# A change to a kernel

A Trainium2 kernel in raw Bass. Each change is traced through the code before it is run; then its result is given, and at the end why.

## The inputs

From the reference program:

~~~python
kernel_name = 'mk_decoder_preln_d1_seqx_r8_b2b85b'
~~~

The reference program's inputs, by name, type and shape:

~~~text
x: float32 [32, 56, 256]
ctx_2048: float32 [32, 1500, 256]
mask_BxS2_ik0: int32 [32, 1500]
L0_attn_W_kvd: float32 [256, 64]
L0_attn_b_kvd: float32 [64]
L0_attn_W_ku: float32 [64, 2048]
L0_attn_b_ku: float32 [2048]
L0_attn_W_vu: float32 [64, 2048]
L0_attn_b_vu: float32 [2048]
L0_attn_W_kr: float32 [64, 1024]
L0_attn_b_kr: float32 [1024]
L0_attn_W_qd: float32 [256, 192]
L0_attn_b_qd: float32 [192]
L0_attn_W_qu: float32 [192, 2048]
L0_attn_b_qu: float32 [2048]
L0_attn_W_qr: float32 [192, 1024]
L0_attn_b_qr: float32 [1024]
L0_attn_W_o: float32 [2048, 256]
L0_attn_b_o: float32 [256]
L0_xattn_Wq: float32 [256, 256]
L0_xattn_bq: float32 [256]
L0_xattn_Wk: float32 [256, 256]
L0_xattn_bk: float32 [256]
L0_xattn_Wv: float32 [256, 256]
L0_xattn_bv: float32 [256]
L0_xattn_Wo: float32 [256, 256]
L0_xattn_bo: float32 [256]
L0_xattn_ln_gamma: float32 [256]
L0_xattn_ln_beta: float32 [256]
L0_xattn_residual_scale: float32 []
L0_ffn_w_gating: float32 [2, 256, 1024]
L0_ffn_w_linear: float32 [1024, 256]
~~~

## The kernel

This version passes the check below. Parts that the changes do not touch are left out, as marked.

~~~python
from contextlib import ExitStack
import numpy as np
import concourse.bass as bass
from concourse import mybir
F32 = mybir.dt.float32
F32R = mybir.dt.float32r
BF16 = mybir.dt.bfloat16
FP8 = mybir.dt.float8e4
I32 = mybir.dt.int32
ACT = mybir.ActivationFunctionType
ALU = mybir.AluOpType
AX_X = mybir.AxisListType.X
P = 128
B, S, H = 32, 56, 256
KT = H // P
PAIRS = B // 2
T = 2 * S
SUP = 4
PPS = PAIRS // SUP
N = PPS * T
# ... lines 21 to 26 left out
ROUNDS = PAIRS // PPR
# ... lines 28 to 39 left out
PR = 4
# ... lines 41 to 45 left out
FT = F // P
FP8_MAX = 240.0
WCH = 1024
WSTART = 3
def build(nc, d, out):
    with ExitStack() as ctx:
        banks = ctx.enter_context(nc.psum_tensor("banks", [P, 8, 512], F32))
        bank = [banks[:, i, :] for i in range(8)]
        X = ctx.enter_context(nc.sbuf_tensor("X", [T, PAIRS, H], F32))
        ident = ctx.enter_context(nc.sbuf_tensor("ident", [P, P], F32))
        MV2 = ctx.enter_context(nc.sbuf_tensor("MV2", [T, PAIRS, 2], F32))
        latent_attention(nc, d, (bank, X, (MV2,), ident, banks))
        MV3 = ctx.enter_context(nc.sbuf_tensor("MV3", [T, PAIRS, 2], F32))
        WG8 = ctx.enter_context(nc.sbuf_tensor("WG8", [P, 2 * KT * F], BF16))
        WL8 = ctx.enter_context(nc.sbuf_tensor("WL8", [P, FT * H], BF16))
        mem = (bank, X, (MV2, MV3, WG8, WL8), ident, banks)
        cross_attention(nc, d, mem)
        feed_forward(nc, d, mem, out)
def tools(nc, stack, tag):
    def sb(name, shape, dt=F32):
        return stack.enter_context(nc.sbuf_tensor(f"{tag}_{name}", shape, dt))
    def sem(name):
        return stack.enter_context(nc.semaphore(f"{tag}_{name}"))
    return sb, sem
def norm_buffers(sb, sem, name):
    return dict(
        stats=sb(f"{name}_stats", [T, PAIRS, 6]), mv=sb(f"{name}_mv", [T, PAIRS, 2]),
        var=sb(f"{name}_var", [T, PAIRS]), sd=sb(f"{name}_sd", [T, PAIRS]), rstd=sb(f"{name}_rstd", [T, PAIRS]),
# ... lines 74 to 76 left out
def norm_vector(nc, dve, n, rows):
    for g in range(PAIRS):
        nc.vector.bn_stats(n["stats"][:, g, :], rows[:, g, :]).then_inc(n["stats_done"], 1)
    for g in range(PAIRS):
        dve.wait_ge(n["stats_done"], g + 1)
        nc.vector.bn_aggr(n["mv"][:, g, :], n["stats"][:, g, :]).then_inc(n["aggregated"], 1)
    dve.wait_ge(n["aggregated"], PAIRS)
    norm_scales(nc, dve, n)
def norm_scales(nc, dve, n):
    nc.vector.tensor_scalar(n["var"][:, :], n["mv"][:, :, 1], EPS, None, ALU.add).then_inc(n["var_ready"], 1)
# ... lines 87 to 92 left out
def normalize(nc, n, out, rows, g):
    return nc.vector.tensor_scalar(out, rows[:, g, :], n["mv"][:, g, 0:1], n["rstd"][:, g:g + 1],
                                   ALU.subtract, ALU.mult)
def transpose_rows(nc, pe, XN, ident, bank, xn_ready, bank_read, turned):
    n = 0
    for s in range(SUP):
        pe.wait_ge(xn_ready, PPS * (s + 1))
        for kt in range(KT):
            if n >= 4:
                pe.wait_ge(bank_read, n - 3)
            for p in range(PPS):
                mm = nc.tensor.transpose(bank[n % 4][:, p * T:(p + 1) * T],
                                         XN[:, s * PPS + p, kt * P:(kt + 1) * P], ident[0:T, 0:T])
# ... lines 106 to 112 left out
def latent_attention(nc, d, mem):
    bank, X, ffm, ident, banks = mem
# ... lines 115 to 137 left out
def fold_weights(nc, d, mem, la):
    bank, X, ffm, ident, banks = mem
    XT, WD, bD, Aq, AqS, U, BQ, CC, WKR, WKS, BKR, BQS, BKS, WVO, OB, COS, SIN, MASK = la
    ATTN_LOADS = 21
    with ExitStack() as stack:
# ... lines 143 to 154 left out
        XN = sb("XN", [T, PAIRS, H])
# ... lines 156 to 161 left out
        zeroed, ones_ready, prod_ready, bvb_ready = sem("zeroed"), sem("ones_ready"), sem("prod_ready"), sem("bvb_ready")
# ... lines 163 to 176 left out
        with nc.Block() as block:
            @block.sync
            def _(sp):
                sp.dma_start(X[:, :, :], d["x"].rearrange("(g t) h -> t g h", t=T)).then_inc(x_in, 16)
# ... lines 181 to 210 left out
            def _(pool):
# ... lines 212 to 214 left out
                nc.gpsimd.tensor_tensor(PROD[:, :], BQU[:, :], KUA[:, :, KVC], ALU.mult).then_inc(prod_ready, 1)
# ... lines 216 to 218 left out
            def _(dve):
                dve.wait_ge(x_in, 16)
                norm_vector(nc, dve, n1, X)
                for g in range(PAIRS):
                    normalize(nc, n1, XN[:, g, :], X, g).then_inc(xn_ready, 1)
# ... lines 224 to 232 left out
                for i in range(2):
                    dve.wait_ge(high_ready, i + 1)
                    nc.vector.tensor_tensor(Aq[1][i][:, :, :], AW[i][:, :, :], Aq[0][i][:, :, :], ALU.subtract).then_inc(low_ready, 1)
                dve.wait_ge(high_ready, 3)
                nc.vector.tensor_tensor(WKR[1][:, :], KRW[:, :], WKR[0][:, :], ALU.subtract).then_inc(low_ready, 1)
# ... lines 238 to 240 left out
                nc.vector.tensor_tensor(OB[:, :], bank[7][0:T, 0:H], BO[:, :], ALU.add).then_inc(small_read, 1)
# ... lines 242 to 265 left out
            def _(pe):
# ... lines 267 to 282 left out
                pe.wait_ge(prod_ready, 1)
# ... lines 284 to 299 left out
def latent_loop(nc, mem, la):
    bank, X, ffm, ident, banks = mem
# ... lines 302 to 313 left out
    with ExitStack() as stack:
# ... lines 315 to 363 left out
        with nc.Block() as block:
            @block.tensor
            def _(pe):
                def split_products(dst, first_rows, stacked, k):
                    if first_rows is not None:
                        for a, c in ((0, 0), (0, 1), (1, 0)):
                            nc.tensor.matmul(dst, first_rows(a), CP[c][:, :], start=(a == c), stop=False)
                    for a in range(2):
                        mm = nc.tensor.matmul(dst, stacked(a), CS[:, k, :], start=(first_rows is None and a == 0), stop=(a == 1))
# ... lines 373 to 528 left out
            def _(dve):
                def cosines(r, k, kind, dst, rows, bias):
                    at = place(k, kind)
                    dve.wait_ge(tile_done, r * READS + at - 1)
                    return nc.vector.scalar_tensor_tensor(out=seqs(dst), in0=seqs(bank[at % 4][rows, 0:NR]), scalar=bias[rows, :],
                                                          in1=by_seq(COS, rows), op0=ALU.add, op1=ALU.mult)
                def sines(r, k, kind, dst, bias):
                    at = place(k, kind)
                    dve.wait_ge(tile_done, r * READS + at - 1)
                    nc.vector.scalar_tensor_tensor(out=seqs(dst), in0=seqs(bank[at % 4][:, 0:NR]), scalar=bias[:, k:k + 1],
                                                   in1=by_seq(SIN, slice(0, P)), op0=ALU.add, op1=ALU.mult).then_inc(tile_read, 1)
                def mask(u):
                    dve.wait_ge(s_done, u + 1)
                    nc.vector.tensor_tensor(SC[u % 2][:, :, :], heads(bank[S_BANK][0:T, 0:4 * T]),
                                            MASK[:, :].unsqueeze(1).to_broadcast([T, 4, T]), ALU.add).then_inc(s_masked, 1)
# ... lines 544 to 550 left out
                def full_maximum(u):
                    dve.wait_ge(max_ready, u + 1)
                    nc.vector.tensor_tensor(MC[u % 2][:, :], MX[u % 2][:, :], constants(CQ, u), ALU.add).then_inc(mc_ready, 1)
                def exp_offset(u):
                    dve.wait_ge(mc_ready, u + 1)
                    nc.vector.scalar_tensor_tensor(out=NM[u % 2][:, :], in0=MC[u % 2][:, :], scalar=-A_SCALE,
                                                   in1=constants(CQS, u), op0=ALU.mult, op1=ALU.add).then_inc(nmax_ready, 1)
# ... lines 558 to 564 left out
                def residual(pair):
                    p = pair % 2
                    dve.wait_ge(o_done, pair + 1)
                    nc.vector.tensor_tensor(TO[p][:, :], bank[O_BANK][0:T, 0:H], OB[:, :], ALU.add).then_inc(o_read, 1)
                    dve.wait_ge(o_read, pair + 1)
                    nc.vector.tensor_tensor(X[:, pair, :], X[:, pair, :], TO[p][:, :], ALU.add).then_inc(x_added, 1)
                def norm_stats(pair):
                    dve.wait_ge(x_added, pair + 1)
                    nc.vector.bn_stats(NS[:, :], X[:, pair, :]).then_inc(n2_stats, 1)
# ... lines 574 to 576 left out
                for r, k, u, project in steps(5):
                    if project and k == 0:
                        dve.wait_ge(c_read, r * C_READS + 1)
                        nc.vector.scalar_tensor_tensor(out=CP[1][:, :], in0=c_tile(0), scalar=bD[:, 0:1],
                                                       in1=CP[0][:, :], op0=ALU.add, op1=ALU.subtract).then_inc(c_low, 1)
                        dve.wait_ge(c_read, r * C_READS + 3)
                        for m in (1, 2):
                            low = CS[P - KVC:P, m - 1, :]
                            nc.vector.scalar_tensor_tensor(out=low, in0=c_tile(m)[P - KVC:P, :], scalar=bD[P - KVC:P, m:m + 1],
                                                           in1=low, op0=ALU.add, op1=ALU.subtract).then_inc(c_low, 1)
# ... lines 587 to 592 left out
                    if project and k == 1:
# ... lines 594 to 596 left out
                        nc.vector.tensor_tensor(CQ[r % 2][:, :, :], bank[CONSTS % 4][0:T, 0:PPR * NH].rearrange("t (p h) -> t p h", p=PPR),
                                                CC[:, :].unsqueeze(1).to_broadcast([T, PPR, NH]), ALU.add).then_inc(tile_read, 1)
# ... lines 599 to 630 left out
            def _(pool):
# ... lines 632 to 637 left out
                def add_sines(dst, k, src, before):
                    for q in range(2):
# ... lines 640 to 643 left out
                        nc.gpsimd.tensor_tensor(dst[rows, h, :], dst[rows, h, :], src[k % 2][rows, :], ALU.add).then_inc(rope_ready, 1)
# ... lines 645 to 660 left out
def cross_attention(nc, d, mem):
    bank, X, ffm, ident, banks = mem
# ... lines 663 to 682 left out
def cross_queries(nc, d, mem, xa, bq, CTX, CH, CW):
    bank, X, ffm, ident, banks = mem
    WK, WV, WO, bk, bv, BO, RS, GAM, BET, QT, D4, D2, SCL, BIA = xa
    with ExitStack() as stack:
        sb, sem = tools(nc, stack, "xq")
        XN = sb("XN", [T, PAIRS, H])
# ... lines 689 to 706 left out
        with nc.Block() as block:
# ... lines 708 to 720 left out
            def _(dve):
                def clamp_chunk(c):
                    src, _dst, at = chunks[c]
                    dve.wait_ge(wg_in if src is WR else wl_in, 16)
                    nc.vector.tensor_scalar(TF[c][:, :], src[:, at], FP8_MAX, -FP8_MAX, ALU.min, ALU.max, saturate=False)
                    dve.wait_ge(wq_half, c + 1)
                    nc.vector.tensor_scalar(CF[c][:, :], HF[c][:, :], FP8_MAX / 2, -FP8_MAX / 2, ALU.min, ALU.max).then_inc(wq_clamped, 1)
                def finish_chunk(c):
                    _src, dst, at = chunks[c]
                    dve.wait_ge(wq_rest, c + 1)
                    nc.vector.scalar_tensor_tensor(out=dst[:, at], in0=CF[c][:, :], scalar=2.0, in1=TF[c][:, :],
                                                   op0=ALU.mult, op1=ALU.add).then_inc(wq_ready, 1)
                norm_scales(nc, dve, n2)
                for g in range(PAIRS):
                    normalize(nc, n2, XN[:, g, :], X, g).then_inc(xn_ready, 1)
# ... lines 736 to 739 left out
                for n in range(SUP * KT):
# ... lines 741 to 743 left out
                    nc.vector.scalar_tensor_tensor(out=QT[1][:, m, at], in0=bank[4 + n % 4][:, 0:N], scalar=bq[:, m:m + 1],
                                                   in1=QT[0][:, m, at], op0=ALU.add, op1=ALU.subtract).then_inc(q_read, 1)
# ... lines 746 to 754 left out
            def _(pool):
# ... lines 756 to 761 left out
                nc.gpsimd.tensor_scalar(BIA[:, :], AT[:, :], CLIP, -CLIP, ALU.mult, ALU.add).then_inc(mask_step, 1)
                for i, (parts, whole) in enumerate(((WK, WK0), (WV, WV0))):
                    pool.wait_ge(high_ready, i + 1)
                    nc.gpsimd.tensor_tensor(parts[1][:, :, :], whole[:, :, :], parts[0][:, :, :], ALU.subtract).then_inc(low_ready, 1)
                for c in range(len(chunks)):
                    pool.wait_ge(wq_clamped, c + 1)
                    nc.gpsimd.tensor_tensor(CF[c][:, :], HF[c][:, :], CF[c][:, :], ALU.subtract).then_inc(wq_rest, 1)
                for i in range(MADE):
                    pool.wait_ge(ctx_high, i + 1)
                    nc.gpsimd.tensor_tensor(context_piece(CW, i), context_piece(CTX, i), context_piece(CH, i), ALU.subtract)
            @block.scalar
            def _(act):
                def half_chunk(c):
                    src, _dst, at = chunks[c]
                    act.wait_ge(wg_in if src is WR else wl_in, 16)
                    nc.scalar.activation(HF[c][:, :], src[:, at], ACT.Copy, scale=0.5, saturate=False).then_inc(wq_half, 1)
# ... lines 778 to 807 left out
def cross_loop(nc, d, mem, xa, CTX, CH, CW):
    bank, X, ffm, ident, banks = mem
# ... lines 810 to 816 left out
    with ExitStack() as stack:
# ... lines 818 to 854 left out
        def pairs(eng, body):
            for g in range(PAIRS):
                body(g, g == 0, g == PAIRS - 1)
# ... lines 858 to 861 left out
        with nc.Block() as block:
# ... lines 863 to 876 left out
            def _(pool):
                nc.gpsimd.memset(ONES[:, :], 1.0).then_inc(ones_ready, 1)
                pool.wait_ge(ones_ready, 1)
                def add_delta(g, step):
# ... lines 881 to 883 left out
                    elif step == 1:
                        pool.wait_ge(affine, g * 2 + 1)
                        nc.gpsimd.tensor_tensor(DL[:, :], DL[:, :], BET[:, :], ALU.add).then_inc(affine, 1)
                    else:
                        pool.wait_ge(affine, g * 2 + 2)
                        xg = X[:, bass.ds(g, 1), :]
                        nc.gpsimd.tensor_tensor(xg, xg, DL[:, :].unsqueeze(1), ALU.add).then_inc(x_added, 1)
# ... lines 891 to 902 left out
                def pair(g, first, last):
                    for s in range(2 * STEPS):
# ... lines 905 to 907 left out
                        if more(last, s, C_AHEAD):
                            i = (s + C_AHEAD) % STEPS
                            pool.wait_ge(ctx_high, g * 2 * STEPS + s + 1)
                            nc.gpsimd.tensor_tensor(context_piece(CW, i), context_piece(CTX, i), context_piece(CH, i), ALU.subtract).then_inc(ctx_low, 1)
# ... lines 912 to 925 left out
                for step in range(len(ADD_DELTA)):
                    add_delta(PAIRS - 1, step)
            @block.tensor
            def _(pe):
# ... lines 930 to 1031 left out
                project(PAIRS - 1)
            @block.scalar
            def _(act):
# ... lines 1035 to 1085 left out
                delta_rstd(PAIRS - 1)
            @block.vector
            def _(dve):
# ... lines 1089 to 1092 left out
                def add_tile(b, j, n, i, t):
                    if t >= 1:
# ... lines 1095 to 1098 left out
                        nc.vector.tensor_tensor(ACC[j][:, :, :], prev[:, :, :], PB[t % PR][:, :, :], ALU.add).then_inc(summed, 1)
                def keys_low(p, i):
# ... lines 1101 to 1103 left out
                    nc.vector.scalar_tensor_tensor(out=KX[1][:, m, at], in0=bank[K_BANK][:, 0:CK], scalar=bk[:, m:m + 1],
                                                   in1=KX[0][:, m, at], op0=ALU.add, op1=ALU.subtract).then_inc(k_ready, 1)
                def by_head(at):
                    return bank[O_BANK][:, at:at + KT * PAIR_COLS].rearrange("p (k h s) -> p k h s", k=KT, h=2)
                def read_output(b):
# ... lines 1109 to 1113 left out
                    nc.vector.scalar_tensor_tensor(out=OR[:, :, :], in0=src[:, :, 1, :], scalar=D2[:, 1:2], in1=OM[:, :, :],
                                                   op0=ALU.mult, op1=ALU.add).then_inc(o_read, 1)
# ... lines 1116 to 1118 left out
                    nc.vector.scalar_tensor_tensor(out=DR[:, :, :], in0=src[:, :, 1, :], scalar=D2[:, 1:2], in1=DM[:, :, :],
                                                   op0=ALU.mult, op1=ALU.add).then_inc(d_read, 1)
                def normalize_output(b, j, step):
                    if step == 0:
                        dve.wait_ge(d_read, b + 1)
                        nc.vector.scalar_tensor_tensor(out=DE[:, :, :], in0=DR[:, :, :], scalar=1e-8, in1=DR[:, :, :],
                                                       op0=ALU.mult, op1=ALU.add).then_inc(post, 1)
# ... lines 1126 to 1132 left out
                    else:
                        dve.wait_ge(post, b * POST + 3)
                        nc.vector.tensor_tensor(CN[:, :, j * S:(j + 1) * S], CR[:, :, :], bv[:, :].unsqueeze(2).to_broadcast([P, KT, S]),
                                                ALU.add).then_inc(cn_ready, 1)
                def read_delta(g):
                    dve.wait_ge(delta_done, g + 1)
                    nc.vector.scalar_tensor_tensor(out=DL[:, :], in0=bank[K_BANK][0:T, 0:H], scalar=RS[:, 0:1], in1=BO[:, :],
                                                   op0=ALU.mult, op1=ALU.add).then_inc(delta_ready, 1)
# ... lines 1141 to 1143 left out
                def delta_step(g, i):
# ... lines 1145 to 1148 left out
                    elif i == 2:
                        nc.vector.tensor_scalar(DV[:, :], DMV[:, 1:2], EPS, None, ALU.add).then_inc(dn_var, 1)
                    elif i == 3:
                        nc.vector.tensor_scalar(DL[:, :], DL[:, :], DMV[:, 0:1], DR_[:, 0:1], ALU.subtract, ALU.mult).then_inc(dn_ready, 1)
                    elif i == 4:
                        nc.vector.bn_stats(NS[:, :].unsqueeze(1), X[:, bass.ds(g, 1), :]).then_inc(n3_stats, 1)
# ... lines 1155 to 1197 left out
                read_delta(PAIRS - 1)
                for step in range(DELTA_STEPS):
                    await_step(PAIRS - 1, step)
                    delta_step(PAIRS - 1, step)
def feed_forward(nc, d, mem, out):
    bank, X, ffm, ident, banks = mem
    with ExitStack() as stack:
# ... lines 1205 to 1208 left out
        XQ = sb("XQ", [T, PAIRS, H], BF16)
        X8 = sb("X8", [T, PAIRS, H], FP8)
        var, sd, rstd = (sb(f"n3_{n}", [T, PAIRS]) for n in ("var", "sd", "rstd"))
# ... lines 1212 to 1216 left out
        PR_ = [sb(f"PR{i}", [P, N], BF16) for i in range(2)]
        H8 = [sb(f"H8{i}", [P, N], FP8) for i in range(2)]
        T8 = [sb(f"T8{i}", [P, N], FP8) for i in range(4)]
        C8 = [sb(f"C8{i}", [P, N], BF16) for i in range(2)]
        D8 = [sb(f"D8{i}", [P, N], BF16) for i in range(2)]
        A8 = [sb(f"A8{i}", [P, FT, N], BF16) for i in range(2)]
        Y = [sb(f"Y{i}", [T, H], BF16) for i in range(2)]
        R = [sb(f"R{i}", [T, H]) for i in range(PPS)]
        gu_done, gate_ready, up_ready, gv_ready, prod_ready, t_ready, half_ready = (
            sem(s) for s in ("gu_done", "gate_ready", "up_ready", "gv_ready", "prod_ready", "t_ready", "half_ready"))
        clamped, rest_ready, a_ready, y_done, y_ready, r_ready = (
            sem(s) for s in ("clamped", "rest_ready", "a_ready", "y_done", "y_ready", "r_ready"))
        stored = [sem(f"stored{p}") for p in range(PPS)]
        FF_UNITS = SUP * FT
        ROWS_AT, TURN_AT, OUT_LAG = {1: 0, 2: 1, 3: 2, 4: 3}, 5, 6
        def pair_after(n):
            i = n - FT - OUT_LAG
            return (i // FT) * PPS + i % FT if i >= 0 and i % FT < PPS else None
        def outputs_before(n):
            return sum(pair_after(i) is not None for i in range(n))
        def turned_half(kt):
            return bank[6 + kt][:, H:H + N // 2].bitcast(BF16)
        with nc.Block() as block:
            @block.tensor
            def _(pe):
                def turn(s, n):
                    pe.wait_ge(xq_ready, s + 1)
                    if s:
                        pe.wait_ge(bank_read, KT * s)
                        if outputs_before(n):
                            pe.wait_ge(y_ready, outputs_before(n))
                    for kt in range(KT):
                        for p in range(PPS):
                            mm = nc.tensor.transpose(turned_half(kt)[:, p * T:(p + 1) * T], XQ[:, s * PPS + p, kt * P:(kt + 1) * P],
                                                     IDB[0:T, 0:T])
                        mm.then_inc(turned, 1)
                def output(g):
                    it, p = g // PPS, g % PPS
                    pe.wait_ge(a_ready, it * FT + FT)
                    if p == 0:
                        pe.wait_ge(bank_read, KT * min(SUP, it + 3))
                    if g >= 2:
                        pe.wait_ge(y_ready, g - 1)
                    for m in range(FT):
                        mm = nc.tensor.matmul(bank[6 + g % 2][0:T, 0:H], A8[it % 2][:, m, p * T:(p + 1) * T], WL8[:, m * H:(m + 1) * H],
                                              start=(m == 0), stop=(m == FT - 1))
                    mm.then_inc(y_done, 1)
                pe.wait_ge(id_ready, 1)
                turn(0, 0)
                for n in range(FF_UNITS):
                    it, m = n // FT, n % FT
                    if m == 0:
                        pe.wait_ge(bank_read, KT * (it + 1))
                    if n >= 3:
                        pe.wait_ge(gate_ready, n - 2)
                        pe.wait_ge(up_ready, n - 2)
                    for a in range(2):
                        for kt in range(KT):
                            w = WG8[:, ((a * KT + kt) * F + m * P):((a * KT + kt) * F + (m + 1) * P)]
                            mm = nc.tensor.matmul(bank[2 * (n % 3) + a][:, 0:N], w, XB[:, kt, it * N:(it + 1) * N],
                                                  start=(kt == 0), stop=(kt == KT - 1))
                    mm.then_inc(gu_done, 1)
                    if m == TURN_AT and it + 1 < SUP:
                        turn(it + 1, n)
                    if pair_after(n) is not None:
                        output(pair_after(n))
                for g in range(outputs_before(FF_UNITS), PAIRS):
                    output(g)
            @block.scalar
            def _(act):
                def keep_turned(s):
                    for kt in range(KT):
                        act.wait_ge(turned, s * KT + kt + 1)
                        nc.scalar.activation(XB[:, kt, s * N:(s + 1) * N], turned_half(kt), ACT.Copy).then_inc(bank_read, 1)
                act.wait_ge(var_ready, 1)
                nc.scalar.activation(sd[:, :], var[:, :], ACT.Sqrt).then_inc(sd_ready, 1)
                nc.scalar.activation(IDB[:, :], ident[:, :], ACT.Copy).then_inc(id_ready, 1)
                keep_turned(0)
                for n in range(FF_UNITS + 2):
                    if n < FF_UNITS:
                        i = n % 2
                        act.wait_ge(gu_done, n + 1)
                        nc.scalar.activation(G[i][:, :], bank[2 * (n % 3)][:, 0:N], ACT.Copy).then_inc(gate_ready, 1)
                        if n >= 2:
                            act.wait_ge(prod_ready, n - 1)
                        nc.scalar.activation(UP[i][:, :], bank[2 * (n % 3) + 1][:, 0:N], ACT.Copy).then_inc(up_ready, 1)
                        act.wait_ge(gate_ready, n + 1)
                        nc.scalar.activation(GV[i][:, :], G[i][:, :], ACT.Gelu_apprx_tanh).then_inc(gv_ready, 1)
                        if n % FT == TURN_AT and n // FT + 1 < SUP:
                            keep_turned(n // FT + 1)
                    if n >= 2:
                        u = n - 2
                        act.wait_ge(prod_ready, u + 1)
                        if u >= 2:
                            act.wait_ge(rest_ready, u - 1)
# ... lines 1312 to 1323 stand in the diff
                    nc.vector.tensor_scalar(X8[:, g, :], X[:, g, :], MV3[:, g, 0:1], rstd[:, g:g + 1],
                                            ALU.subtract, ALU.mult, saturate=False).then_inc(x8_ready, 1)
                def widen(s):
                    at = slice(s * PPS, (s + 1) * PPS)
                    dve.wait_ge(x8_ready, (s + 1) * PPS)
                    nc.vector.tensor_copy(XQ[:, at, :], X8[:, at, :]).then_inc(xq_ready, 1)
                def keep_output(g):
                    dve.wait_ge(y_done, g + 1)
# ... lines 1332 to 1337 stand in the diff
                dve.wait_ge(rstd_ready, 1)
# ... lines 1339 to 1363 stand in the diff
                        dve.wait_ge(t_ready, u + 1)
                        nc.vector.scalar_tensor_tensor(out=A8[(u // FT) % 2][:, u % FT, :], in0=D8[u % 2][:, :], scalar=2.0, in1=T8[u % 4][:, :],
                                                       op0=ALU.mult, op1=ALU.add).then_inc(a_ready, 1)
                    it, m = n // FT, n % FT
                    if it + 1 < SUP and m in ROWS_AT:
                        rows((it + 1) * PPS + ROWS_AT[m])
# ... lines 1370 to 1378 stand in the diff
                    for p in range(PPS):
                        sp.wait_ge(r_ready, it * PPS + p + 1)
                        sp.dma_start(out[bass.ds((it * PPS + p) * T, T), :], R[p][:, :]).then_inc(stored[p], 16)
                for p in range(PPS):
                    sp.wait_ge(stored[p], 16 * SUP)
def tables():
    freq = (np.float32(1.0) / np.power(np.float32(10000.0), np.arange(0, RD, 2, dtype=np.float32) / np.float32(RD))).astype(np.float32)
    ang = np.arange(S, dtype=np.float32)[None, :] * freq[:, None]
    cos, sin = np.cos(ang).astype(np.float32), np.sin(ang).astype(np.float32)
    rows = np.arange(T)
    seen = (rows[:, None] // S == rows[None, :] // S) & (rows[None, :] <= rows[:, None])
    part = np.arange(P)
    return {
        "cos": np.concatenate([cos] * (P // HR), 0),
        "sin": np.concatenate([-sin, sin] * (P // RD), 0),
        "mask_add": np.where(seen, np.float32(0.0), np.float32(-1e30)).astype(np.float32),
        "ident": np.eye(P, dtype=np.float32),
        "diag4": ((part[:, None] % 64) // XD == np.arange(4)[None, :]).astype(np.float32),
        "diag2": ((part[:, None] % 32) // XD == np.arange(2)[None, :]).astype(np.float32),
    }
def kernel(**inputs):
    import concourse.bacc as bacc
    from concourse.bass_utils import run_bass_kernel_spmd as run
    a = {k: np.asarray(v) for k, v in inputs.items()}
    def row(v):
        return np.ascontiguousarray(np.broadcast_to(v.reshape(1, -1), (T, v.size)))
    def heads(w):
        return w.T.reshape(NH, HD, -1).transpose(1, 0, 2)
    la, xa, ff = "L0_attn_", "L0_xattn_", "L0_ffn_"
    arrays = {
        "x": a["x"].reshape(B * S, H),
        "ctxT": a["ctx_2048"].transpose(0, 2, 1),
        "mask": a["mask_BxS2_ik0"].reshape(B, TILES, TK).transpose(2, 0, 1).reshape(TK, B * TILES),
        "W_quT": heads(a[la + "W_qu"])[:, :, [*range(QC), *range(P, QC)]], "ku": np.concatenate([heads(a[la + "W_ku"]), a[la + "b_ku"].reshape(NH, HD).T[:, :, None]], 2), "W_vuT": heads(a[la + "W_vu"]),
        "b_qu": a[la + "b_qu"].reshape(NH, HD).T, "b_vu": a[la + "b_vu"].reshape(NH, HD).T,
        "W_o": a[la + "W_o"], "b_o": row(a[la + "b_o"]),
        "W_qd": a[la + "W_qd"], "W_kvd": a[la + "W_kvd"],
        "b_d": np.concatenate([a[la + "b_qd"], a[la + "b_qd"][P:], a[la + "b_kvd"], a[la + "b_kvd"]]).reshape(3, P).T,
        "W_qr": a[la + "W_qr"], "W_kr": a[la + "W_kr"],
        **{b: a[la + b].reshape(NH // 2, 2 * RD).T for b in ("b_qr", "b_kr")},
        **{b + "_swapped": a[la + b].reshape(NH // 2, 2, 2, HR)[:, :, ::-1].reshape(NH // 2, 2 * RD).T for b in ("b_qr", "b_kr")},
        "bo": row(a[xa + "bo"]), "rs": row(a[xa + "residual_scale"]),
        "gamma": row(a[xa + "ln_gamma"]), "beta": row(a[xa + "ln_beta"]),
        "w_gating": a[ff + "w_gating"], "w_linear": a[ff + "w_linear"],
        **{w: a[xa + w].T for w in ("Wq", "Wk", "Wv", "Wo")},
        **{b: a[xa + b].reshape(KT, P).T for b in ("bq", "bk", "bv")},
        **tables(),
    }
    arrays = {k: np.ascontiguousarray(v) for k, v in arrays.items()}
    nc = bacc.Bacc("TRN2", target_bir_lowering=False, num_devices=1)
    d = {k: nc.dram_tensor(f"in_{k}", v.shape, mybir.dt.from_np(v.dtype), kind="ExternalInput").ap() for k, v in arrays.items()}
    out = nc.dram_tensor("out", (B * S, H), F32, kind="ExternalOutput").ap()
    build(nc, d, out)
    r = run(nc, [{f"in_{k}": v for k, v in arrays.items()}], core_ids=[0])
    return r.results[0]["out"].reshape(B, S, H)
~~~

## The check

Each version is built for the chip and then run in the instruction-level simulator with its race detector on. The run must end, and the outputs must be finite and agree with the reference within bounds. A version can fail by a data race, a semaphore race, a deadlock, NaN or inf, wrong values, a read of memory that it has not written, or a refusal by the build. The simulator fills memory that was never written with NaN and refuses most reads of bytes that still belong to an earlier tile.

## Change 1, to the kernel above

~~~diff
--- before.py
+++ after.py
@@ -1312,12 +1312,11 @@
                         nc.scalar.activation(H8[u % 2][:, :], PR_[u % 2][:, :], ACT.Copy, scale=0.5, saturate=False).then_inc(half_ready, 1)
             @block.gpsimd
             def _(pool):
-                for g in range(PAIRS):
-                    it, p = g // PPS, g % PPS
-                    pool.wait_ge(y_ready, g + 1)
-                    if it:
-                        pool.wait_ge(stored[p], it * 16)
-                    nc.gpsimd.tensor_tensor(R[p][:, :], X[:, g, :], Y[g % 2][:, :], ALU.add).then_inc(r_ready, 1)
+                for u in range(FF_UNITS):
+                    pool.wait_ge(clamped, u + 1)
+                    if u >= 2:
+                        pool.wait_ge(a_ready, u - 1)
+                    nc.gpsimd.tensor_tensor(D8[u % 2][:, :], H8[u % 2][:, :], C8[u % 2][:, :], ALU.subtract).then_inc(rest_ready, 1)
             @block.vector
             def _(dve):
                 def rows(g):
@@ -1332,6 +1331,12 @@
                     if g >= 2:
                         dve.wait_ge(r_ready, g - 1)
                     nc.vector.tensor_copy(Y[g % 2][:, :], bank[6 + g % 2][0:T, 0:H]).then_inc(y_ready, 1)
+                def add_output(g):
+                    it, p = g // PPS, g % PPS
+                    dve.wait_ge(y_ready, g + 1)
+                    if it:
+                        dve.wait_ge(stored[p], it * 16)
+                    nc.vector.tensor_tensor(R[p][:, :], X[:, g, :], Y[g % 2][:, :], ALU.add).then_inc(r_ready, 1)
                 nc.vector.tensor_scalar(var[:, :], MV3[:, :, 1], EPS, None, ALU.add).then_inc(var_ready, 1)
                 dve.wait_ge(sd_ready, 1)
                 nc.vector.reciprocal(rstd[:, :], sd[:, :]).then_inc(rstd_ready, 1)
@@ -1339,25 +1344,26 @@
                 for g in range(PPS):
                     rows(g)
                 widen(0)
-                for n in range(FF_UNITS + 2):
-                    u = n - 2
-                    if u >= 0:
+                for n in range(FF_UNITS + 3):
+                    if 2 <= n < FF_UNITS + 2:
+                        u = n - 2
                         dve.wait_ge(half_ready, u + 1)
                         nc.vector.tensor_scalar(C8[u % 2][:, :], H8[u % 2][:, :], FP8_MAX / 2, -FP8_MAX / 2, ALU.min, ALU.max).then_inc(clamped, 1)
                     if n < FF_UNITS:
                         i = n % 2
                         dve.wait_ge(up_ready, n + 1)
                         dve.wait_ge(gv_ready, n + 1)
-                        if u >= 0:
-                            dve.wait_ge(half_ready, u + 1)
+                        if n >= 2:
+                            dve.wait_ge(t_ready, n - 1)
                         nc.vector.tensor_tensor(PR_[i][:, :], GV[i][:, :], UP[i][:, :], ALU.mult).then_inc(prod_ready, 1)
-                    if u >= 0:
-                        dve.wait_ge(clamped, u + 1)
-                        nc.vector.tensor_tensor(D8[u % 2][:, :], H8[u % 2][:, :], C8[u % 2][:, :], ALU.subtract).then_inc(rest_ready, 1)
-                    if n < FF_UNITS:
-                        dve.wait_ge(prod_ready, n + 1)
-                        nc.vector.tensor_scalar(T8[n % 4][:, :], PR_[n % 2][:, :], FP8_MAX, -FP8_MAX, ALU.min, ALU.max, saturate=False).then_inc(t_ready, 1)
-                    if u >= 0:
+                    if 1 <= n < FF_UNITS + 1:
+                        u = n - 1
+                        dve.wait_ge(prod_ready, u + 1)
+                        nc.vector.tensor_scalar(T8[u % 4][:, :], PR_[u % 2][:, :], FP8_MAX, -FP8_MAX, ALU.min, ALU.max, saturate=False).then_inc(t_ready, 1)
+                    if n < FF_UNITS and pair_after(n) is not None:
+                        keep_output(pair_after(n))
+                    if n >= 3:
+                        u = n - 3
                         if u >= 2 * FT:
                             dve.wait_ge(y_done, (u // FT - 1) * PPS)
                         dve.wait_ge(rest_ready, u + 1)
@@ -1370,9 +1376,12 @@
                         if ROWS_AT[m] == PPS - 1:
                             widen(it + 1)
                     if n < FF_UNITS and pair_after(n) is not None:
-                        keep_output(pair_after(n))
+                        add_output(pair_after(n))
                 for g in range(outputs_before(FF_UNITS), PAIRS):
                     keep_output(g)
+                    if g > outputs_before(FF_UNITS):
+                        add_output(g - 1)
+                add_output(PAIRS - 1)
             @block.sync
             def _(sp):
                 for it in range(SUP):
~~~

### Trace

1. Inventory, in diff order.
 - Pool block: the output adds (X, Y, R; y_ready, stored, r_ready) give way to `D8 = H8 - C8` for u in 0..FF_UNITS-1, waiting on clamped and a_ready and incrementing rest_ready.
 - Vector: new `add_output(g)` does the removed add, with the same waits.
 - Vector loop: FF_UNITS + 3 trips. Clamp C8 for unit n-2, PR_ for unit n, T8 for unit n-1, `keep_output` moved ahead of A8, A8 for unit n-3.
 - After rows and widen: `add_output(pair_after(n))`. The tail interleaves `keep_output(g)` with `add_output(g-1)` and ends with `add_output(PAIRS - 1)`.

2. Legality of the moved operations. Pool reads H8 (FP8) and C8 (BF16) and writes D8 (BF16), all SBUF tensors of [P, N]. The Trainium skill's PSUM page bars GpSimd from PSUM, but none of these is in PSUM. Each Pool core handles its own partitions of all three operands, so no data crosses cores. The Vector add takes X (F32) and Y (BF16), both starting at partition 0, into R (F32). No name is new and no space is added.

3. Does Pool read finished H8 and C8? It waits `clamped, u + 1`. That increment rides on the clamp of unit u, issued after `dve.wait_ge(half_ready, u + 1)`, and half_ready rides on the Scalar write of H8. For u=0 the values are half_ready 1, clamped 1. For the last unit they are FF_UNITS each. Both producers precede the read.

4. Can D8 be overwritten while A8 reads it? Pool unit 2 waits a_ready 1, so A8 unit 0 has completed. Unit 10 waits a_ready 9, so unit 8 has completed. Units 0 and 1 use fresh slots. The A8 read of unit u waits rest_ready u+1. Both directions are covered.

5. C8[u%2] at trip n=u+2 overwrites unit u-2, now read by another engine. Trip n-1 ran A8 for unit n-4=u-2, behind rest_ready u-1, which is that Pool read's completion. Example: trip 4 clamps unit 2, and trip 3 waited rest_ready 1. For H8, Scalar unit u waits rest_ready u-1. Pool unit u-2 had itself waited clamped u-1, so the Vector reader is finished too.

6. PR_[n%2] at trip n overwrites unit n-2, whose readers are the T8 clamp and the Scalar half. The old explicit half_ready wait is gone from this spot. Does anything replace it? The first block runs for 2 <= n < FF_UNITS + 2 and waits half_ready n-1, covering unit n-2. The new wait t_ready n-1 covers T8 of unit n-2, issued at trip n-1. Trip 2 gives half_ready 1 and t_ready 1. Trip FF_UNITS-1 waits FF_UNITS-2 for both. The slot is free.

7. T8 has four slots. Trip n writes unit n-1 over unit n-5, whose A8 ran at trip n-2. The skill's PSUM page calls the Vector queue strict FIFO, and its Vector page says that the next op does not start until the pipe empties. This is a later write after an earlier read on that queue, two trips apart, so the stale-read hazard of a write followed by a read does not apply. A8 unit n-3 waits t_ready n-2, so the value it reads is complete. Live units at trip n are n-1, n-2 and n-3, which fit four slots.

8. Loop ends. Clamp runs units 0..FF_UNITS-1 (n to FF_UNITS+1), T8 runs 0..FF_UNITS-1 (n to FF_UNITS), and A8 runs 0..FF_UNITS-1 (n to FF_UNITS+2). No unit is skipped. At n >= FF_UNITS, `it` is at least SUP, so the rows branch stays off, and the pair branches are guarded.

9. Could the longer pipeline cycle? Scalar trip n waits prod_ready n-1, from Vector trip n-2, and rest_ready n-3, from Pool unit n-4. That unit needs clamped n-3 (Vector trip n-2) and a_ready n-5 (unit n-6, Vector trip n-3). Vector trip n waits half_ready n-1 and up_ready/gv_ready n+1 from Scalar trip n. Every edge reaches the same trip in program order or an earlier trip. PE unit n needs gate_ready and up_ready n-2.

10. PE `turn(it+1, n)` at m=5 needs xq_ready from `widen` at Vector trip n-1 (m=4). That trip needs gu_done of n at most, which PE has already signalled. Its keep_output, if any, waits on an output issued by PE at n-1 or earlier. Scalar's keep_turned at n waits for this turn, and Vector trip n follows both. No ring forms.

11. Outputs. `output(g)` for p=0 sits at n=(it+1)FT+6 and waits a_ready (it+1)FT. The last such A8 is unit (it+1)FT-1, at Vector trip (it+1)FT+2, one trip later than before but still four ahead. Moving keep_output before A8 of trip n is therefore harmless. A8's y_done wait at unit kFT asks for (k-1)*PPS outputs, at trip kFT+3 instead of kFT+2. F is in omitted lines. The required count is unchanged, and PE is allowed further ahead than in the old schedule.

12. Y and R. In the loop, keep(g) then add(g) run in one trip, and the add waits y_ready g+1. keep(g) waits r_ready g-1, so add(g-2) has completed. With first=outputs_before(FF_UNITS), the tail order is keep(first), keep(first+1), add(first), keep(first+2), add(first+1), and so on to add(15). keep(first+2) needs r_ready first+1, supplied by add(first) just before. At first itself, loop adds reach first-1. Each g is added once, so r_ready reaches 16. R[p] for it>=1 waits stored[p] at it*16, the full count of every earlier store from that slot; the DMA waits r_ready for its own row.

13. Bank use. Banks 6 and 7 hold both turned halves (Scalar reads) and outputs (Vector reads), and the skill's PSUM page warns that even read against read collides. Can the earlier keep_output overlap keep_turned? Each later turn waits y_ready outputs_before(n), so prior keep reads are complete before Scalar is released. The next group's first output waits bank_read through the turned group, so Scalar is finished before Vector reads. PE reuses a bank only after y_ready g-1. These guards follow semaphores, not the position in the Vector trip.

14. Semaphore owners: rest_ready moves wholly to Pool, r_ready wholly to Vector, and clamped, t_ready and a_ready stay on Vector. No counter gains a second producer.

15. The arithmetic stays H8-C8, then 2*D8+T8, and X+Y, with unchanged types. The riskiest new access is Vector rewriting C8 while Pool may still read it; the previous trip's `dve.wait_ge(rest_ready, u + 1)` in the A8 block closes it. No fault remains from the printed lines, so the forecast is a pass.

Verdict before the run: it passes the check (chance of passing: 94 in 100).

### Result

The version passed the check. It also gave the right result on a Trainium2 chip.

## Why change 1 passed

A near version failed with a data race:

~~~text
RaceCondition: Single-core race (core 0)
WRITE(ff_PR0) without proper synchronization with prior op READ(ff_PR0) which is DVE instruction #2317, but this WRITE is only synchronized with DVE instructions through #2315.
Prior Instruction I-28646 : DVE TensorScalarPtr wait:S[ff_prod_ready]>=1 out=[dt.float8e4@ff_T80_set:[[448, 128], [1, 448]]] in=[dt.bfloat16@ff_PR0_set:[[448, 128], [1, 448]], 240, -240] op0=AluOpType.min reverse0=False op1=AluOpType.max reverse1=False apply_transpose=False is_tensor_scalar_addr=False is_scalar_tensor_tensor=False is_tensor_tensor_scan=False negate_second_output=False  update:S[ff_t_ready]++1
[cut]
~~~

From that version to this one:

~~~diff
--- before.py
+++ after.py
@@ -1329,4 +1329,6 @@
                 def keep_output(g):
                     dve.wait_ge(y_done, g + 1)
+                    if g >= 2:
+                        dve.wait_ge(r_ready, g - 1)
                     nc.vector.tensor_copy(Y[g % 2][:, :], bank[6 + g % 2][0:T, 0:H]).then_inc(y_ready, 1)
                 def add_output(g):
@@ -1352,4 +1354,6 @@
                         dve.wait_ge(up_ready, n + 1)
                         dve.wait_ge(gv_ready, n + 1)
+                        if n >= 2:
+                            dve.wait_ge(t_ready, n - 1)
                         nc.vector.tensor_tensor(PR_[i][:, :], GV[i][:, :], UP[i][:, :], ALU.mult).then_inc(prod_ready, 1)
                     if 1 <= n < FF_UNITS + 1:
~~~

The easiest place to break is the reuse of `PR_`. The change delays the T8 clamp by one trip, so unit 0's clamp reads `PR_[0]` at trip 1 and unit 2's product overwrites it at trip 2. The old loop clamped unit n in trip n. `half_ready` proves only that Scalar's read of `PR_` ended; it says nothing of the Vector clamp. The added `dve.wait_ge(t_ready, n - 1)` covers exactly that read: at trip 2 it waits for `t_ready` 1, which unit 0's clamp increments.

The near version lacks this wait. Its message names the prior read, DVE #2317: a clamp into `ff_T80` that waits `S[ff_prod_ready]>=1`, which is unit 0's. The write is only "synchronized with DVE instructions through #2315". The message does not print the writing instruction; it is likely unit 2's product. The rule comes from the message: a Vector write over bytes that an earlier Vector instruction reads needs a wait or an explicit drain, and queue order does not count.

The handover to Pool holds too. Pool waits `clamped, u + 1` before it reads C8, and `rest_ready` is awaited before C8 is rewritten. How the near version would behave on a chip is not run.

The trace in hindsight. The forecast was right. Step 6 decided it: it asked about the slot's two readers and gave each its wait, `half_ready` n-1 and `t_ready` n-1.

Step 7 rests on a false ground: "the stale-read hazard of a write followed by a read does not apply", with FIFO order taken as enough. The message refuses exactly such a Vector write after an earlier Vector read. The true guard is `dve.wait_ge(prod_ready, u + 1)`: at trip n it awaits `prod_ready` n, from the product of trip n-1, queued after the A8 of trip n-2 that read the slot.

Step 15 ranks C8 as riskiest; its guard is real. Step 11 left F unread; the result settles that no deadlock follows there.

To carry over. When a change delays a read on one engine past the trip that used to hold it, check that the later overwrite of that buffer waits on the reader's own semaphore, on that of a compute instruction queued after the reader on its engine, or on that of an instruction whose engine had itself waited for the reader before it, or, where both are on one engine, that an explicit drain stands between them, even when both instructions are on the Vector queue.
